# A change to a kernel

A Trainium2 kernel in Tile for eight cores. Each change is traced through the code before it is run; then its result is given, and at the end why.

## The inputs

From the reference program:

~~~python
kernel_name = 'mk_xattn_ffn_d1_seqx_r8_f7040b'
~~~

The reference program's inputs, by name, type and shape, before any split over the cores:

~~~text
x: bfloat16 [16, 128, 256]
ctx_2048: bfloat16 [16, 128, 256]
L0_xattn_Wq: bfloat16 [512, 256]
L0_xattn_Wk: bfloat16 [256, 64]
L0_xattn_Wv: bfloat16 [256, 64]
L0_xattn_Wsk: bfloat16 [256, 64]
L0_xattn_Wsv: bfloat16 [256, 64]
L0_xattn_Wo: bfloat16 [256, 256]
L0_ffn_w1: bfloat16 [1024, 256]
L0_ffn_w2: bfloat16 [256, 1024]
~~~

## The kernel

This version passes the check below.

~~~python
import ml_dtypes
import numpy as np
import concourse.bass as bass
import concourse.tile as tile
from concourse import mybir
ACT = mybir.ActivationFunctionType
ALU = mybir.AluOpType
ENG = mybir.EngineType
BF = mybir.dt.bfloat16
F16 = mybir.dt.float16
F32 = mybir.dt.float32
AX = mybir.AxisListType
EPS = 1e-5
MAGIC = 1536.0
NEG = -1.0e30
ALL = [list(range(8))]
def input_shard_spec():
    eight = ("core_a", "core_b", "hbm")
    return {
        "x": (eight, None, None),
        "ctx_2048": (eight, None, None),
        "L0_ffn_w1": (eight, None),
        "L0_ffn_w2": (None, eight),
    }
def _bias_table():
    kk = np.arange(32)[:, None]
    qq = np.arange(32)[None, :]
    def lane(delta, window):
        ok = (delta >= 0) & (delta < window)
        return delta, ok
    main = [lane(32 + qq - kk, 64), lane(32 + qq - kk, 32), lane(qq - kk, 64), lane(qq - kk, 32)]
    extra = [lane(qq - kk, 64), lane(qq - kk, 32), lane(64 + qq - kk, 64), lane(64 + qq - kk, 64)]
    out = np.zeros((128, 8, 3, 4, 32), np.float32)
    for h in range(32):
        slope = 2.0 ** (-8.0 * h / 32)
        for t, lanes in enumerate((main, main, extra)):
            for l, (delta, ok) in enumerate(lanes):
                r = 32 * ((l + (h // 4) % 2) % 4)
                out[r : r + 32, h // 4, t, h % 4] = np.where(ok, -slope * delta, NEG)
    return out.reshape(128, 3072).astype(ml_dtypes.bfloat16)
def kernel(tc, ins, outs):
    nc = tc.nc
    out = outs[0]
    x, ctxt = ins["x"], ins["ctx_2048"]
    bias_d = nc.inline_tensor(_bias_table(), name="bias_tab")
    ident_d = nc.inline_tensor(np.eye(128, dtype=np.float32).astype(ml_dtypes.bfloat16), name="ident_tab")
    gm = np.zeros((128, 4), np.float32)
    for p in range(128):
        gm[p, (p % 32) // 8] = 1.0 / np.sqrt(8.0)
    gmask_d = nc.inline_tensor(gm, name="gmask_tab")
    with (
        tc.sbuf_pool(name="const", bufs=1) as cp,
        tc.sbuf_pool(name="work", bufs=2) as wp,
        tc.sbuf_pool(name="pexp", bufs=4) as pp,
        tc.psum_pool(name="psum", bufs=1) as ps_pool,
    ):
        def bank(shape, dtype, name, b):
            return ps_pool.tile(shape, dtype, name=name, offset=2048 * b)
        xs = cp.tile([128, 2, 256], BF, name="xs")
        cs = cp.tile([128, 2, 256], BF, name="cs")
        wq = cp.tile([128, 4, 256], BF, name="wq")
        wk = cp.tile([128, 2, 2, 64], BF, name="wk")
        wv = cp.tile([128, 2, 2, 64], BF, name="wv")
        wo = cp.tile([128, 2, 256], BF, name="wo")
        woc = cp.tile([128, 2, 257], BF, name="woc")
        ws = cp.tile([128, 2, 256], BF, name="ws")
        bt = cp.tile([128, 8, 3, 128], BF, name="bt")
        idb = cp.tile([128, 128], BF, name="idb")
        idh = cp.tile([128, 128], F16, name="idh")
        gmask = cp.tile([128, 4], F32, name="gmask")
        mhalf = cp.tile([128, 4], F32, name="mhalf")
        ones = cp.tile([128, 128], F32, name="ones")
        warm = cp.tile([128, 512], BF, name="warm")
        dummy = cp.tile([128, 1], F32, name="dummy")
        wkx = cp.tile([128, 2, 2, 8, 4, 8], BF, name="wkx")
        vt = [cp.tile([128, 6, 8, 9], BF, name=f"vt{b}") for b in range(2)]
        atc = cp.tile([128, 2, 2, 128], BF, name="atc")
        atx = [cp.tile([128, 2, 128], BF, name=f"atx{b}") for b in range(2)]
        kt = [cp.tile([128, 2, 4, 2, 32], BF, name=f"kt{b}") for b in range(2)]
        kx = [cp.tile([128, 2, 3, 128], BF, name=f"kx{b}") for b in range(2)]
        qb = [cp.tile([128, 2, 4, 128], BF, name=f"qb{b}") for b in range(2)]
        pv = [bank([128, 4, 128], F32, f"pv{i}", 6 + i) for i in range(2)]
        ss = cp.tile([128, 2], F32, name="ss")
        rs = cp.tile([128, 8, 2], F32, name="rs")
        wt_mine = cp.tile([128, 4, 128], BF, name="wt_mine")
        wt = cp.tile([128, 8, 4, 128], BF, name="wt")
        mine = [cp.tile([128, 256], BF, name=f"mine{b}") for b in range(2)]
        ev = [cp.tile([128, 8, 256], BF, name=f"ev{b}") for b in range(2)]
        irms = cp.tile([128, 2], F32, name="irms")
        rms = cp.tile([128, 2], F32, name="rms")
        V, S, G, T = nc.vector, nc.scalar, nc.gpsimd, nc.tensor
        with (
            tc.manual_schedule(engines={ENG.PE, ENG.Activation, ENG.DVE, ENG.Pool, ENG.SP}),
            tc.collective(
                replica_groups=ALL, shared_outs=[rs[:], wt[:], ev[0][:], ev[1][:]], sems=4
            ) as cc,
        ):
            sem_ss, sem_wt, sem_0, sem_1 = cc.sems
            btv = bias_d[:, :].rearrange("p (h t c) -> p h t c", h=8, t=3)
            nc.sync.dma_start(out=xs[:], in_=x.rearrange("b t d -> t b d"))
            S.dma_start(out=cs[:], in_=ctxt.rearrange("b t d -> t b d"))
            nc.sync.dma_start(out=idb[:], in_=ident_d[:, :])
            S.dma_start(out=wk[:, 0], in_=ins["L0_xattn_Wsk"].rearrange("(k p) c -> p k c", p=128))
            nc.sync.dma_start(out=wk[:, 1], in_=ins["L0_xattn_Wk"].rearrange("(k p) c -> p k c", p=128))
            nc.sync.dma_start(out=wq[:], in_=ins["L0_xattn_Wq"].rearrange("(k p) c -> p k c", p=128))
            nc.sync.dma_start(out=gmask[:], in_=gmask_d[:, :])
            nc.sync.dma_start(out=bt[:, 0:2], in_=btv[:, 0:2])
            nc.sync.dma_start(out=ws[:, 0], in_=ins["L0_ffn_w1"][:, :])
            nc.sync.dma_start(
                out=ws[:, 1].rearrange("p (k f) -> p k f", k=2),
                in_=ins["L0_ffn_w2"].rearrange("(k p) f -> p k f", p=128),
            )
            nc.sync.dma_start(out=wv[:, 0], in_=ins["L0_xattn_Wsv"].rearrange("(k p) c -> p k c", p=128))
            nc.sync.dma_start(out=wv[:, 1], in_=ins["L0_xattn_Wv"].rearrange("(k p) c -> p k c", p=128))
            nc.sync.dma_start(out=bt[:, 2:8], in_=btv[:, 2:8])
            nc.sync.dma_start(out=wo[:], in_=ins["L0_xattn_Wo"].rearrange("(k p) c -> p k c", p=128))
            V.memset(warm[:].bitcast(F32), 0.0)
            V.memset(dummy[:], 0.0)
            for b in range(2):
                V.memset(pv[b][:], 0.0)
            S.activation(out=dummy[:], in_=dummy[:], func=ACT.Exp)
            G.memset(mhalf[:, 0:2], -0.5)
            G.memset(mhalf[:, 2:4], 0.5)
            G.memset(ones[:], 1.0)
            def init_v(b):
                G.memset(vt[b][:], 0.0)
                G.memset(vt[b][:, 0:3, :, 8:9], 1.0)
                for ty, lanes in ((3, (0, 1)), (4, (3,)), (5, (2,))):
                    for l in lanes:
                        G.memset(vt[b][32 * l : 32 * l + 32, ty, :, 8:9], 1.0)
            G.memset(kx[0][:], 0.0)
            init_v(0)
            def expand_k(s, eng):
                eng(
                    out=wkx[:, s].rearrange("p k h g d -> p (k h) g d"),
                    in_=wk[:, s].rearrange("p k (h d) -> p (k h) d", d=8).unsqueeze(2).broadcast_to([128, 16, 4, 8]),
                )
            expand_k(0, S.copy)
            def wake(n, bk):
                t = bank([128, 512], F32, f"wake{wake.n}", bk)
                wake.n += 1
                for _ in range(n):
                    T.matmul(t[:], warm[:, 0:128], warm[:], start=True, stop=True, skip_group_check=True)
            wake.n = 0
            wake(6, 2)
            mvs, ves, rstd, xn, xc = [], [], [], [], []
            for b in range(2):
                st = wp.tile([128, V.BN_STATS_DIM], F32, name=f"st{b}")
                mv = cp.tile([128, 3], F32, name=f"mv{b}")
                V.bn_stats(out=st[:], in_=xs[:, b])
                V.bn_aggr(out=mv[:, 0:2], in_=st[:])
                V.tensor_scalar(out=mv[:, 2:3], in0=mv[:, 1:2], scalar1=EPS, scalar2=None, op0=ALU.add)
                r = cp.tile([128, 1], F32, name=f"rstd{b}")
                G.tensor_tensor(out=r[:], in0=mv[:, 2:3], in1=mhalf[:, 0:1], op=ALU.pow)
                mvs.append(mv)
                rstd.append(r)
                xn.append(cp.tile([128, 256], BF, name=f"xn{b}"))
                xc.append(cp.tile([128, 256], F32, name=f"xc{b}"))
                if b == 0:
                    expand_k(1, G.tensor_copy)
            G.memset(kx[1][:], 0.0)
            init_v(1)
            tpc = bank([128, 4, 128], BF, "tpc", 4)
            for b in range(2):
                for c in range(2):
                    T.transpose(tpc[:, 2 * b + c], cs[:, b, c * 128 : c * 128 + 128], idb[:])
            S.copy(out=atc[:].rearrange("p b k t -> p (b k) t"), in_=tpc[:])
            wake(1, 2)
            def norm(b):
                V.tensor_scalar(
                    out=xn[b][:], in0=xs[:, b], scalar1=mvs[b][:, 0:1], scalar2=rstd[b][:, 0:1], op0=ALU.subtract, op1=ALU.mult
                )
                tp = bank([128, 2, 128], BF, f"tpx{b}", (5, 3)[b])
                for c in range(2):
                    T.transpose(tp[:, c], xn[b][:, c * 128 : c * 128 + 128], idb[:])
                V.tensor_copy(out=atx[b][:], in_=tp[:])
            def act(b, s, kc):
                return atc[:, b, kc] if s == 0 else atx[b][:, kc]
            kps, qps = {}, {}
            def proj_kq(b, ch):
                if b == 0 or ch == 0:
                    nch = 1 if b == 0 else 2
                    kt_ = bank([128, nch, 2, 128], F32, f"kp{b}{ch}", ((0, 4)[ch], 4)[b])
                    qt_ = bank([128, nch, 128], F32, f"qp{b}{ch}", ((1, 5)[ch], 5)[b])
                    for k in range(nch):
                        kps[b, ch + k] = kt_[:, k]
                        qps[b, ch + k] = qt_[:, k : k + 1]
                kp, qp = kps[b, ch], qps[b, ch]
                for s in range(2):
                    for kc in range(2):
                        T.matmul(
                            kp[:, s],
                            wkx[:, s, kc, 4 * ch : 4 * ch + 4].rearrange("p h g d -> p (h g d)"),
                            act(b, s, kc),
                            start=(kc == 0),
                            stop=(kc == 1),
                        )
                for kc in range(4):
                    T.matmul(
                        qp[:, 0], wq[:, kc, ch * 128 : ch * 128 + 128], act(b, kc // 2, kc % 2), start=(kc == 0), stop=(kc == 3)
                    )
            def evac_k(b, ch):
                S.copy(
                    out=kt[b][:, ch].rearrange("p c s k -> p s c k"),
                    in_=kps[b, ch].rearrange("p s (c k) -> p s c k", k=32),
                )
            def extra_k(b, chs):
                G.tensor_copy(out=kx[b][:, chs, 0, 0:64], in_=kt[b][:, chs, 0].rearrange("p h s k -> p h (s k)"))
                G.tensor_copy(out=kx[b][:, chs, 1, 96:128], in_=kt[b][:, chs, 0, 0])
                G.tensor_copy(out=kx[b][:, chs, 2, 64:96], in_=kt[b][:, chs, 1, 0])
            def evac_q(b, ch):
                V.tensor_tensor(
                    out=qb[b][:, ch],
                    in0=qps[b, ch].broadcast_to([128, 4, 128]),
                    in1=gmask[:].unsqueeze(2).broadcast_to([128, 4, 128]),
                    op=ALU.mult,
                )
            vps = {}
            def proj_v(b):
                vps[b] = vp = bank([128, 4, 64], F32, f"vp{b}", 5 - b)
                for i in range(4):
                    lanes = ((0, i), (1, i), (0, i + 1), (1, i + 1)) if i < 3 else ((0, 0), (1, 0), (0, 1), (0, 0))
                    for kc in range(2):
                        for l, (s, c) in enumerate(lanes):
                            T.matmul(
                                vp[32 * l : 32 * l + 32, i],
                                act(b, s, kc)[:, 32 * c : 32 * c + 32],
                                wv[:, s, kc],
                                start=(kc == 0),
                                stop=(kc == 1),
                                tile_position=(0, 32 * l),
                                skip_group_check=True,
                            )
            def evac_v(b):
                vp = vps[b]
                V.tensor_copy(out=vt[b][:, 0:3, :, 0:8], in_=vp[:, 0:3].rearrange("p i (h d) -> p i h d", d=8))
                for ty, l, n in ((3, 0, 2), (4, 3, 1), (5, 2, 1)):
                    r = slice(32 * l, 32 * l + 32 * n)
                    V.tensor_copy(out=vt[b][r, ty, :, 0:8], in_=vp[r, 3].rearrange("p (h d) -> p h d", d=8))
            pes = {}
            def scores(u):
                b, ch, jp = u // 4, (u // 2) % 2, u % 2
                ps = bank([128, 2, 512], F32, f"sc{u}", (2, 0)[u % 2])
                for jj in range(2):
                    hk = ch * 4 + jp * 2 + jj
                    for l in range(4):
                        k = 32 * ((l + jj) % 4)
                        src = bt[k : k + 32, hk]
                        T.matmul(
                            ps[32 * l : 32 * l + 32, jj],
                            idb[k : k + 32, k : k + 32],
                            bass.AP(src.tensor, src.offset, [src.ap[0], [128, 2], [128, 2], [1, 128]]),
                            start=True, stop=False, skip_group_check=True, tile_position=(k, 32 * l),
                        )
                for t in range(3):
                    for jj in range(2):
                        j = jp * 2 + jj
                        r = slice(32 * j, 32 * j + 32)
                        i = t + 1
                        T.matmul(
                            ps[:, jj, 128 * t : 128 * t + 128],
                            kt[b][r, ch, t : t + 2].rearrange("p c s k -> p (c s k)"),
                            qb[b][r, ch, :, 32 * i : 32 * i + 32],
                            start=False, stop=False, skip_group_check=True, tile_position=(32 * j, 0),
                        )
                for t, i in enumerate((0, 2, 3)):
                    for jj in range(2):
                        j = jp * 2 + jj
                        r = slice(32 * j, 32 * j + 32)
                        T.matmul(
                            ps[:, jj, 384:512],
                            kx[b][r, ch, t],
                            qb[b][r, ch, :, 32 * i : 32 * i + 32],
                            start=False, stop=(t == 2), skip_group_check=True, tile_position=(32 * j, 0),
                        )
                pe = pp.tile([128, 2, 4, 128], BF, name="pe")
                S.activation(
                    out=pe[:].rearrange("p a b c -> p (a b c)"), in_=ps[:].rearrange("p a b -> p (a b)"), func=ACT.Exp
                )
                pes[u] = pe
            def values(u0):
                b, ch = u0 // 4, (u0 // 2) % 2
                pvt = pv[ch]
                for t in range(6):
                    i = (1, 2, 3, 0, 2, 3)[t]
                    for j in range(4):
                        T.matmul(
                            pvt[32 * j : 32 * j + 9, i],
                            vt[b][:, t, ch * 4 + j],
                            pes[u0 + j // 2][:, j % 2, min(t, 3)],
                            start=(t == 0), stop=(t == 5), skip_group_check=True, tile_position=(0, 32 * j),
                        )
            ots = {}
            def finish_heads(b, ch):
                tq = wp.tile([128, 16, 32], F32, name="tq")
                V.transpose(out=tq[:].rearrange("p a b -> p (a b)"), in_=pv[ch][:].rearrange("p a b -> p (a b)"))
                rc = wp.tile([128, 16, 1], F32, name="rc")
                V.reciprocal(out=rc[:], in_=tq[:, :, 8:9])
                on = wp.tile([128, 16, 8], BF, name="on")
                V.tensor_tensor(out=on[:], in0=tq[:, :, 0:8], in1=rc[:].broadcast_to([128, 16, 8]), op=ALU.mult)
                ot = wp.tile([128, 128], BF, name=f"ot{ch}")
                V.transpose(out=ot[:], in_=on[:].rearrange("p a b -> p (a b)"))
                ots[b, ch] = ot
            def weights_sumsq():
                sq = wp.tile([128, 256], BF, name="sq")
                for w in range(2):
                    S.activation(out=sq[:], in_=ws[:, w], func=ACT.Square, accum_out=ss[:, w : w + 1])
                inc = cc.remote_dma_broadcast_einops(rs[:], ss[:], remote_sem=sem_ss, repeat="R p f -> S p R f")
                cc.wait_inc(sem_ss, inc, acquire=[rs[:]])
            ms = cp.tile([128, 2], F32, name="ms")
            def weights_scale():
                tot = wp.tile([128, 2], F32, name="tot")
                V.tensor_reduce(out=tot[:], in_=rs[:].rearrange("p r w -> p w r"), axis=AX.X, op=ALU.add)
                tp = bank([128, 2], F32, "wtot", 4)
                T.matmul(tp[:], ones[:], tot[:], start=True, stop=True)
                V.tensor_scalar(out=ms[:], in0=tp[:], scalar1=1.0 / (1024 * 256), scalar2=EPS, op0=ALU.mult, op1=ALU.max)
                G.tensor_tensor(out=rms[:], in0=ms[:], in1=mhalf[:, 0:2], op=ALU.pow)
            wf = cp.tile([128, 4, 128], F16, name="wf")
            def weights_quant():
                for w in range(2):
                    G.tensor_scalar(
                        out=wf[:, 2 * w : 2 * w + 2].rearrange("p a b -> p (a b)"), in0=ws[:, w],
                        scalar1=rms[:, w : w + 1], scalar2=MAGIC, op0=ALU.mult, op1=ALU.add,
                    )
                G.tensor_tensor(out=irms[:], in0=ms[:], in1=mhalf[:, 2:4], op=ALU.pow)
            def weights_share():
                tp = bank([128, 4, 128], F16, "wtr", 4)
                for c in range(4):
                    T.transpose(tp[:, c], wf[:, c], idh[:])
                wc = wp.tile([128, 4, 128], F16, name="wc")
                V.tensor_scalar(out=wc[:], in0=tp[:], scalar1=MAGIC + 1.0, scalar2=MAGIC - 1.0, op0=ALU.min, op1=ALU.max)
                V.tensor_scalar(out=wt_mine[:], in0=wc[:], scalar1=-MAGIC, scalar2=None, op0=ALU.add)
                inc = cc.remote_dma_broadcast_einops(
                    wt[:].rearrange("p r c f -> p r (c f)"), wt_mine[:].rearrange("p c f -> p (c f)"),
                    remote_sem=sem_wt, repeat="R p f -> S p R f",
                )
                cc.wait_inc(sem_wt, inc, acquire=[wt[:]])
            def center_wo():
                wsum = wp.tile([128, 2], F32, name="wsum")
                V.tensor_reduce(out=wsum[:], in_=wo[:], axis=AX.X, op=ALU.add)
                wneg = wp.tile([128, 2], F32, name="wneg")
                G.tensor_scalar(out=wneg[:], in0=wsum[:], scalar1=-1.0 / 256.0, scalar2=0.0, op0=ALU.mult, op1=ALU.add)
                for c in range(2):
                    G.tensor_scalar(
                        out=woc[:, c, 0:256], in0=wo[:, c], scalar1=wneg[:, c : c + 1], scalar2=1.0, op0=ALU.add, op1=ALU.mult
                    )
                    G.tensor_scalar(
                        out=woc[:, c, 256:257], in0=wneg[:, c : c + 1], scalar1=-1.0, scalar2=0.0, op0=ALU.mult, op1=ALU.add
                    )
            def center_x():
                for b in range(2):
                    nm = wp.tile([128, 1], F32, name="nm")
                    G.tensor_scalar(out=nm[:], in0=mvs[b][:, 0:1], scalar1=-1.0, scalar2=0.0, op0=ALU.mult, op1=ALU.add)
                    G.tensor_scalar(out=xc[b][:], in0=xs[:, b], scalar1=nm[:], scalar2=1.0, op0=ALU.add, op1=ALU.mult)
            st = [dict(), dict()]
            def ffn_a(b, bk):
                yp = bank([128, 257], F32, f"yp{b}", bk[0])
                for ch in range(2):
                    T.matmul(yp[:], ots[b, ch][:], woc[:, ch], start=(ch == 0), stop=(ch == 1))
                c = wp.tile([128, 256], F32, name="cx")
                sc = wp.tile([128, 4], F32, name="scal")
                V.tensor_tensor(out=c[:], in0=yp[:, 0:256], in1=xc[b][:], op=ALU.add)
                V.tensor_reduce(out=sc[:, 0:1], in_=c[:], axis=AX.X, op=ALU.max, apply_absolute_value=True)
                V.tensor_scalar(
                    out=sc[:, 1:2], in0=sc[:, 0:1], scalar1=float(EPS * np.sqrt(EPS)), scalar2=1.0 / 127.0, op0=ALU.max, op1=ALU.mult
                )
                V.reciprocal(out=sc[:, 2:3], in_=sc[:, 1:2])
                uq = wp.tile([128, 256], F16, name="uq")
                V.tensor_scalar(out=uq[:], in0=c[:], scalar1=sc[:, 2:3], scalar2=MAGIC, op0=ALU.mult, op1=ALU.add)
                tp = bank([128, 2, 128], F16, f"tpu{b}", bk[1])
                for k in range(2):
                    T.transpose(tp[:, k], uq[:, k * 128 : k * 128 + 128], idh[:])
                vs = wp.tile([128, 1], F32, name="vs")
                jk = wp.tile([128, 256], BF, name="jkv")
                S.activation(out=jk[:], in_=c[:], func=ACT.Square, accum_out=vs[:])
                m1 = wp.tile([128, 1], F32, name="m1")
                V.tensor_tensor(out=m1[:], in0=yp[:, 256:257], in1=mvs[b][:, 0:1], op=ALU.add)
                hs = wp.tile([128, 4], F32, name="hs")
                G.tensor_scalar(out=hs[:, 1:2], in0=vs[:], scalar1=1.0 / 256.0, scalar2=EPS, op0=ALU.mult, op1=ALU.add)
                G.tensor_tensor(out=hs[:, 2:3], in0=hs[:, 1:2], in1=mhalf[:, 0:1], op=ALU.pow)
                G.tensor_tensor(out=hs[:, 0:1], in0=sc[:, 1:2], in1=irms[:, 0:1], op=ALU.mult)
                G.tensor_tensor(out=hs[:, 3:4], in0=hs[:, 0:1], in1=hs[:, 2:3], op=ALU.mult)
                x1 = wp.tile([128, 256], F32, name="x1")
                G.tensor_scalar(out=x1[:], in0=c[:], scalar1=m1[:], scalar2=1.0, op0=ALU.add, op1=ALU.mult)
                st[b].update(x1=x1, hs=hs, tp=tp)
            def ffn_b(b, bk, eng):
                uqt = wp.tile([128, 2, 128], BF, name="uqt")
                if eng is V:
                    V.tensor_scalar(out=uqt[:], in0=st[b]["tp"][:], scalar1=-MAGIC, scalar2=None, op0=ALU.add)
                else:
                    S.activation(out=uqt[:], in_=st[b]["tp"][:], func=ACT.Copy, bias=-MAGIC)
                st[b]["hp"] = []
                for hf in range(2):
                    hp = bank([128, 512], F32, f"hp{b}{hf}", bk[hf])
                    for c in range(2):
                        T.matmul(hp[:], uqt[:, c], wt[:, 4 * hf : 4 * hf + 4, c], start=(c == 0), stop=(c == 1))
                    st[b]["hp"].append(hp)
            def gelu(b):
                hg = wp.tile([128, 1024], F32, name="hg")
                for hf in range(2):
                    S.activation(
                        out=hg[:, 512 * hf : 512 * hf + 512], in_=st[b]["hp"][hf][:], func=ACT.Gelu, scale=st[b]["hs"][:, 3:4]
                    )
                st[b]["hg"] = hg
            def absmax(b, fused):
                hg = st[b]["hg"]
                hm = wp.tile([128, 3], F32, name="hm")
                s2 = wp.tile([128, 3], F32, name="s2")
                if fused:
                    jk = wp.tile([128, 512], F32, name="jk")
                    V.tensor_tensor_reduce(
                        out=jk[:], in0=hg[:, 0:512], in1=hg[:, 512:1024], scale=1.0, scalar=EPS,
                        op0=ALU.abs_max, op1=ALU.max, accum_out=hm[:, 2:3],
                    )
                else:
                    for hf in range(2):
                        V.tensor_reduce(
                            out=hm[:, hf : hf + 1], in_=hg[:, 512 * hf : 512 * hf + 512], axis=AX.X, op=ALU.max,
                            apply_absolute_value=True,
                        )
                    V.tensor_scalar(out=hm[:, 2:3], in0=hm[:, 0:1], scalar1=hm[:, 1:2], scalar2=EPS, op0=ALU.max, op1=ALU.max)
                V.tensor_scalar(out=s2[:, 0:1], in0=hm[:, 2:3], scalar1=1.0 / 127.0, scalar2=None, op0=ALU.mult)
                V.reciprocal(out=s2[:, 1:2], in_=s2[:, 0:1])
                st[b]["s2"] = s2
            def requant(b, bk, parts):
                hg, s2 = st[b]["hg"], st[b]["s2"]
                hq = wp.tile([128, 1024], F16, name="hq")
                for eng, lo, hi in parts:
                    if eng is S:
                        S.activation(out=hq[:, lo:hi], in_=hg[:, lo:hi], func=ACT.Copy, scale=s2[:, 1:2], bias=MAGIC)
                    else:
                        eng.tensor_scalar(
                            out=hq[:, lo:hi], in0=hg[:, lo:hi], scalar1=s2[:, 1:2], scalar2=MAGIC, op0=ALU.mult, op1=ALU.add
                        )
                G.tensor_tensor(out=s2[:, 2:3], in0=s2[:, 0:1], in1=irms[:, 1:2], op=ALU.mult)
                tps = []
                for hf in range(2):
                    tp = bank([128, 4, 128], F16, f"tph{b}{hf}", bk[hf])
                    for f in range(4):
                        T.transpose(tp[:, f], hq[:, (4 * hf + f) * 128 : (4 * hf + f) * 128 + 128], idh[:])
                    tps.append(tp)
                st[b]["tps"] = tps
            def hq_evac(b, engs):
                st[b]["hqt"] = hqt = wp.tile([128, 8, 128], BF, name="hqt")
                for hf in range(2):
                    if engs[hf] is V:
                        V.tensor_scalar(
                            out=hqt[:, 4 * hf : 4 * hf + 4], in0=st[b]["tps"][hf][:], scalar1=-MAGIC, scalar2=None, op0=ALU.add
                        )
                    else:
                        S.activation(out=hqt[:, 4 * hf : 4 * hf + 4], in_=st[b]["tps"][hf][:], func=ACT.Copy, bias=-MAGIC)
            def ffn_c(b, bk):
                st[b]["fp"] = fp = bank([128, 256], F32, f"fp{b}", bk)
                for f in range(8):
                    T.matmul(fp[:], st[b]["hqt"][:, f], wt[:, f, 2:4], start=(f == 0), stop=(f == 7))
            def result(b):
                V.scalar_tensor_tensor(
                    out=mine[b][:], in0=st[b]["fp"][:], scalar=st[b]["s2"][:, 2:3], in1=st[b]["x1"][:], op0=ALU.mult, op1=ALU.add
                )
            ov = out.rearrange("(r b) t d -> b t r d", r=8)
            def send(b):
                sem = (sem_0, sem_1)[b]
                inc = cc.remote_dma_broadcast_einops(ev[b][:], mine[b][:], remote_sem=sem, repeat="R p f -> S p R f")
                cc.wait_inc(sem, inc, acquire=[ev[b][:]])
                nc.sync.dma_start(out=ov[b], in_=ev[b][:])
            norm(0)
            proj_kq(0, 0)
            norm(1)
            evac_k(0, 0)
            extra_k(0, slice(0, 1))
            evac_q(0, 0)
            proj_kq(0, 1)
            evac_k(0, 1)
            extra_k(0, slice(1, 2))
            evac_q(0, 1)
            weights_sumsq()
            scores(0)
            proj_kq(1, 0)
            proj_kq(1, 1)
            evac_k(1, 0)
            evac_k(1, 1)
            extra_k(1, slice(0, 2))
            scores(1)
            evac_q(1, 0)
            evac_q(1, 1)
            G.tensor_copy(out=idh[:], in_=idb[:])
            proj_v(0)
            proj_v(1)
            evac_v(0)
            scores(2)
            values(0)
            evac_v(1)
            scores(3)
            weights_scale()
            weights_quant()
            finish_heads(0, 0)
            scores(4)
            center_wo()
            weights_share()
            values(2)
            center_x()
            scores(5)
            finish_heads(0, 1)
            scores(6)
            values(4)
            ffn_a(0, (4, 5))
            finish_heads(1, 0)
            scores(7)
            ffn_b(0, (4, 5), V)
            values(6)
            gelu(0)
            finish_heads(1, 1)
            wake(2, 0)
            ffn_a(1, (0, 1))
            wake(1, 2)
            ffn_b(1, (2, 3), S)
            absmax(0, False)
            requant(0, (4, 5), ((G, 0, 512), (G, 512, 1024)))
            gelu(1)
            hq_evac(0, (S, S))
            wake(1, 2)
            ffn_c(0, 6)
            absmax(1, False)
            requant(1, (0, 1), ((V, 0, 512), (S, 512, 1024)))
            result(0)
            send(0)
            hq_evac(1, (V, S))
            ffn_c(1, 7)
            result(1)
            send(1)
~~~

## The check

Each version is built for the chip and then run in the instruction-level simulator with its race detector on. The run must end, and the outputs must be finite and agree with the reference within bounds. A version can fail by a data race, a semaphore race, a deadlock, NaN or inf, wrong values, a read of memory that it has not written, or a refusal by the build. The simulator fills memory that was never written with NaN and refuses most reads of bytes that still belong to an earlier tile. Tile gives a tile its slot at its first write; tiles of one tag take their slots in the order in which the code first writes them, while other ready work may be reordered; a deadlock over slots is found when the kernel is built.

## Change 1, to the kernel above

~~~diff
--- before.py
+++ after.py
@@ -180,8 +180,8 @@
             def proj_kq(b, ch):
                 if b == 0 or ch == 0:
                     nch = 1 if b == 0 else 2
-                    kt_ = bank([128, nch, 2, 128], F32, f"kp{b}{ch}", ((0, 4)[ch], 4)[b])
-                    qt_ = bank([128, nch, 128], F32, f"qp{b}{ch}", ((1, 5)[ch], 5)[b])
+                    kt_ = bank([128, nch, 2, 128], F32, f"kp{b}{ch}", ((0, 4)[ch], 7)[b])
+                    qt_ = bank([128, nch, 128], F32, f"qp{b}{ch}", ((1, 5)[ch], 4)[b])
                     for k in range(nch):
                         kps[b, ch + k] = kt_[:, k]
                         qps[b, ch + k] = qt_[:, k : k + 1]
@@ -324,7 +324,7 @@
                     )
                 G.tensor_tensor(out=irms[:], in0=ms[:], in1=mhalf[:, 2:4], op=ALU.pow)
             def weights_share():
-                tp = bank([128, 4, 128], F16, "wtr", 4)
+                tp = bank([128, 4, 128], F16, "wtr", 5)
                 for c in range(4):
                     T.transpose(tp[:, c], wf[:, c], idh[:])
                 wc = wp.tile([128, 4, 128], F16, name="wc")
@@ -474,56 +474,54 @@
             extra_k(0, slice(1, 2))
             evac_q(0, 1)
             weights_sumsq()
+            G.tensor_copy(out=idh[:], in_=idb[:])
             scores(0)
+            scores(1)
+            weights_scale()
+            proj_v(0)
+            evac_v(0)
+            weights_quant()
+            scores(2)
             proj_kq(1, 0)
             proj_kq(1, 1)
             evac_k(1, 0)
             evac_k(1, 1)
             extra_k(1, slice(0, 2))
-            scores(1)
             evac_q(1, 0)
             evac_q(1, 1)
-            G.tensor_copy(out=idh[:], in_=idb[:])
-            proj_v(0)
+            scores(3)
+            weights_share()
+            center_wo()
+            center_x()
+            scores(4)
+            values(0)
             proj_v(1)
-            evac_v(0)
-            scores(2)
-            values(0)
             evac_v(1)
-            scores(3)
-            weights_scale()
-            weights_quant()
             finish_heads(0, 0)
-            scores(4)
-            center_wo()
-            weights_share()
+            scores(5)
             values(2)
-            center_x()
-            scores(5)
             finish_heads(0, 1)
             scores(6)
+            ffn_a(0, (4, 5))
             values(4)
-            ffn_a(0, (4, 5))
-            finish_heads(1, 0)
             scores(7)
             ffn_b(0, (4, 5), V)
+            finish_heads(1, 0)
             values(6)
             gelu(0)
             finish_heads(1, 1)
-            wake(2, 0)
+            wake(4, 0)
+            absmax(0, False)
             ffn_a(1, (0, 1))
-            wake(1, 2)
+            requant(0, (4, 5), ((G, 0, 512), (G, 512, 1024)))
             ffn_b(1, (2, 3), S)
-            absmax(0, False)
-            requant(0, (4, 5), ((G, 0, 512), (G, 512, 1024)))
+            hq_evac(0, (S, S))
             gelu(1)
-            hq_evac(0, (S, S))
-            wake(1, 2)
             ffn_c(0, 6)
             absmax(1, False)
-            requant(1, (0, 1), ((V, 0, 512), (S, 512, 1024)))
             result(0)
             send(0)
+            requant(1, (0, 1), ((V, 0, 512), (S, 512, 1024)))
             hq_evac(1, (V, S))
             ffn_c(1, 7)
             result(1)
~~~

### Trace

1. The hunks, in order.
 - `proj_kq`: for b=1, `kp10` moves from bank 4 to bank 7 and `qp10` from bank 5 to bank 4.
 - `weights_share`: `wtr` moves from bank 4 to bank 5.
 - Call order: the `idh` copy is earlier; `scores(1)`, `weights_scale`, `proj_v(0)`, `weights_quant` and `scores(2)` come before `proj_kq(1, ·)`; `scores(3)` and `scores(4)` come before `values(0)`; `proj_v(1)` follows `values(0)`; `ffn_a(0)`, `finish_heads(1,0)`, `absmax(0)`, `requant` and `hq_evac` are moved; the wakes change to one `wake(4, 0)`.

2. Early banks. `sc` tiles are 128×2×512 F32, 4096 bytes: even u takes banks 2-3, odd u banks 0-1. `scores(0)` follows the read of `tpx1` (bank 3) in `norm(1)`. `scores(1)` follows `evac_k(0,0)` and `evac_q(0,0)`, which read `kp00` (bank 0) and `qp00` (bank 1). `wtot` in bank 4 follows the read of `kp01` in `evac_k(0, 1)`. `vp0` is at 5-0=5, after `evac_q(0, 1)` read `qp01`. All earlier readers stand earlier in the code.

3. Bank 4 and 5 chain later. Bank 4 goes `wtot` (read by V in `weights_scale`), `qp10` (2×128×4 = 1024 bytes, read by `evac_q(1,·)`), `vp1` (5-1=4, read by `evac_v(1)`), `yp0`, `hp00`, `tph00`. Bank 5 goes `vp0`, `wtr`, `tpu0`, `hp01`, `tph01`. Each reader is issued before the next occupant's writer. Closed.

4. Pool `pexp`, `bufs=4`. Does `scores(4)` before `values(0)` jam? pe0..pe3 fill four slots, so the `S.activation` writing pe4 must wait for the release of pe0, by `values(0)` on PE. Directly ahead of `values(0)` PE has the matmuls of `scores(4)` into banks 2-3; those need sc2 read, by the exp of u=2. `values(0)` needs pe0 and pe1 only. So PE reaches it without ACT's exp 4, and the slot comes free. Next, pe5 takes pe1, released by the same call; pe6 takes pe2 after `values(2)`, and pe7 follows. No cycle here.

5. Bank 7. Who else holds it? `pv = [bank([128, 4, 128], F32, f"pv{i}", 6 + i) ...]` puts `pv[1]` at 2048×7, with 4×128×4 = 2048 bytes, the whole bank. Its first write is `V.memset(pv[b][:], 0.0)` near the top, so it owns the bank from there. Its later accessors are `values(2)` and `values(6)` (matmuls, ch=1) and the transposes in `finish_heads(0,1)` and `finish_heads(1,1)`.

6. `kp10` is `bank([128, 2, 2, 128], F32, ...)`: 2×2×128×4 = 2048 bytes, also all of bank 7. Its first write is in `proj_kq(1, 0)`, after `scores(2)`. Can it get the bank then? A tile is released after all its accessors, and `pv[1]`'s last is the `V.transpose` of `finish_heads(1,1)`. That needs `values(6)`, which sits on PE behind `proj_kq(1, 0)`.

7. Can the order turn round? `tc.manual_schedule` lists PE, so PE follows the code. `values(6)` itself reads pe6 and pe7, made from `scores(6)` and `scores(7)`, which use `kt[1]`, evacuated from `kp10` by `evac_k(1, ·)`. The data dependence closes the loop even without queue order: `kp10` needs `pv[1]` released, and that release needs `kp10`'s data.

8. Would a pool that merely overlays tiles at an offset save it? The numbers could then be right: `values` rewrites rows 32j to 32j+8 with start=True at t=0, and only columns 0 to 8 of `tq` are used. But `V.transpose` reads all 128 rows of `pv[1]`, and the untouched rows would hold `kp10`'s bytes, which the ownership rule would refuse. The printed lines show a pool tile held from first write to release, so waiting is the stronger reading.

9. Tail. `fp0` in bank 6 follows `finish_heads(1,0)`; `fp1` in bank 7 follows `finish_heads(1,1)`. `wake(4, 0)` and `yp1` at bank 0 follow exp 7's read of sc7. `hp1` in banks 2-3 follows sc6. `requant(0)` has `s2` from the earlier `absmax(0, False)`. The `idh` copy precedes `wtr`. No fault found there.

10. Weighing: the one fault is bank 7, claimed by `kp10` while `pv[1]` is live, a cycle on every schedule. A slot cycle is found at build. The lesser alternative is a refused read of foreign bytes in `finish_heads(0,1)`. The forecast is deadlock.

Verdict before the run: it deadlocks (chance of passing: 8 in 100).

### Result

The version deadlocked.

~~~text
concourse.bass_interp.DeadlockException: Deadlock detected!
Tile kp10_385 (needed by I-387, InstMatmult from kernel.py::191) is waiting for a slot of tag 'offset=14336 bytes=2048 bufs=1 align_bytes=32' of pool 'psum' (bufs=1); all of that tag's slots are held by pv1_135.
If the tiles on a line above must be live at the same time, raise bufs= for their tag or give some of them another tag.
If tiles on the same bytes must be live at the same time, give one of them other bytes, for example with offset= or a larger ring window.
Core 0, ins I-388, InstMatmult from kernel.py::191 deadlocked waiting for instruction I-387, InstMatmult from kernel.py::191 to start in instruction I-388
Core 0, ins I-389, InstMatmult from kernel.py::191 deadlocked waiting for instruction I-388, InstMatmult from kernel.py::191 to start in instruction I-389
Core 0, ins I-391, InstMatmult from kernel.py::199 deadlocked waiting for instruction I-390, InstMatmult from kernel.py::191 to start in instruction I-391
Core 0, ins I-392, InstMatmult from kernel.py::199 deadlocked waiting for instruction I-391, InstMatmult from kernel.py::199 to start in instruction I-392
Core 0, ins I-393, InstMatmult from kernel.py::199 deadlocked waiting for instruction I-392, InstMatmult from kernel.py::199 to start in instruction I-393
Core 0, ins I-395, InstMatmult from kernel.py::191 deadlocked waiting for instruction I-394, InstMatmult from kernels/tile_own_a
~~~

## Trying a fix

Steps 5 to 7 found it: `kp10_385`, first written by I-387, waits for offset 14336 (7×2048, bank 7), held by `pv1_135`. It needs a bank free from `evac_v(0)` until `evac_k(1, 1)`: bank 5 is, between `vp0` and `wtr`; bank 4 holds `qp10`.

~~~diff
--- before.py
+++ after.py
@@ -181,5 +181,5 @@
                 if b == 0 or ch == 0:
                     nch = 1 if b == 0 else 2
-                    kt_ = bank([128, nch, 2, 128], F32, f"kp{b}{ch}", ((0, 4)[ch], 7)[b])
+                    kt_ = bank([128, nch, 2, 128], F32, f"kp{b}{ch}", ((0, 4)[ch], 5)[b])
                     qt_ = bank([128, nch, 128], F32, f"qp{b}{ch}", ((1, 5)[ch], 4)[b])
                     for k in range(nch):
~~~

Bank 5 now runs `qp01`, `vp0`, `kp10`, `wtr`, `tpu0`; each is last read before the next one's first write in the code, and 2048 bytes fit exactly. `pv1` keeps bank 7 and its zeros. The remaining risk is `scores(4)` before `values(0)`: exp 4 waits for `pe0`, but PE reaches `values(0)` without exp 4, since banks 2-3 need only exp 2. A fault hidden in the moved tail is possible but none appears in the recount. Chance of passing: 87 in 100.

The patched version passed the check.

The run confirms that bank 5 is free for `kp10` and that `scores(4)` may precede `values(0)` with four `pexp` slots; the patched version was not run on a chip. The patch cures the fault. It gives up only the new bank 7: `kp10` now waits for `evac_v(0)` to read `vp0`, and `wtr` for `evac_k(1, 1)`. The moves passed together; none was tested alone.

## Why change 1 failed

A tile holds its slot from its first write to its release, and a tile placed on the same bytes waits for that release. This is Tile's slot rule. Before the change, `pv[1]` shared bank 7 only with `fp1`, whose first write in `ffn_c(1, 7)` comes after the last read of `pv[1]` in `finish_heads(1,1)`; `kp10` lay in bank 4 and `qp10` in bank 5.

On a chip. The build stops while the instructions are being ordered, so no program exists and nothing reaches a chip.

The trace in hindsight. Steps 5 to 7 hold and decided the case: the whole-bank sizes, the early memset as first write, and the loop through `kt[1]`. The message settles the doubt in step 8: a tile placed by offset waits while another is live on its bytes. The refused read named in steps 8 and 10 was never reached. The patched version keeps the moves accepted in steps 2, 3, 4 and 9, and it passed; in bank 5 it only puts `kp10` between `vp0` and `wtr`.

To carry over. When a PSUM tile is moved to another fixed bank, list every tile whose bytes touch that bank, a larger tile that starts in another bank included, from its first write, an early memset included, to its last use. Check that the last use of each tile written there earlier does not have to wait for the new tile's first write, whether through data or through the order of an engine's queue.
